# A change to a kernel

A Trainium2 kernel in raw Bass. Each change is traced through the code before it is run; then its result is given, and at the end why.

## The inputs

From the reference program:

~~~python
kernel_name = 'mk_conv_seq_d2_conv_nchw512_r2_c64233'
~~~

The reference program's inputs, by name, type and shape:

~~~text
x: float32 [8, 256, 48, 48]
L0_conv_Wk: float32 [256, 256]
L0_conv_bk: float32 [256]
L0_conv_Wq: float32 [256, 256]
L0_conv_bq: float32 [256]
L0_conv_Wv: float32 [256, 256]
L0_conv_bv: float32 [256]
L0_conv_Wp: float32 [256, 256]
L0_conv_bp: float32 [256]
L1_conv_w_qkv: float32 [768, 256]
L1_conv_w_dw: float32 [768, 1, 5, 5]
L1_conv_w_pw: float32 [96, 8, 8]
L1_conv_w_proj: float32 [256, 512]
L1_conv_bn_gamma: float32 [256]
L1_conv_bn_beta: float32 [256]
~~~

## The kernel

This version passes the check below. Parts that the changes do not touch are left out, as marked.

~~~python
from contextlib import ExitStack
import concourse.bass as bass
from concourse import mybir
from concourse.alu_op_type import AluOpType as ALU
ACT = mybir.ActivationFunctionType
F32 = mybir.dt.float32
F32R = mybir.dt.float32r
AX = mybir.AxisListType
P = 128
NIMG, C, H, W = 8, 256, 48, 48
HW = H * W
CT = C // P
CHUNK = 8 * W
NCH = HW // CHUNK
# ... lines 15 to 35 stand in the diff
def slot_of(product):
    _, source, half = PRODUCTS[product]
    return 2 * source + half
def wait_count(eng, sem, value):
    if isinstance(value, int) and value <= 0:
        return
    eng.wait_ge(sem, value)
def settle(eng, value):
    return value if isinstance(value, int) else eng.snap(value)
def image_of(array, i):
    return array[i] if isinstance(i, int) else array[bass.ds(i, 1)].rearrange("o p c t -> p (o c) t")
def cut(array, *shapes):
    pieces, first = [], 0
    for shape in shapes:
        size = 1
        for n in shape:
            size *= n
        names = "abc"[:len(shape)]
        pieces.append(array[:, first:first + size].rearrange(
            f"p ({' '.join(names)}) -> p {' '.join(names)}", **{k: n for k, n in zip(names, shape)}))
        first += size
    return pieces
def phase_l0(nc, dram, sem):
    with ExitStack() as ctx:
        def sb(name, shape, dtype=F32):
            return ctx.enter_context(nc.sbuf_tensor(name, shape, dtype))
        def ps(name, shape):
            return ctx.enter_context(nc.psum_tensor(name, shape, F32))
# ... lines 64 to 72 left out
        ident = sb("ident0", [P, P])
# ... lines 74 to 101 left out
        x_in, x_out = (x_in0, x_in1), (x_out0, x_out1)
        NW = 5
# ... lines 104 to 320 left out
            def image(n, par, nxt):
                for g in range(NPAIR):
                    pool.wait_ge(q_recip, n * NPAIR + g + 1)
                    qh = qs[:, g].rearrange("p t h d -> p (t h) d")
                    nc.gpsimd.tensor_tensor(qh, qh, qrc[:, g % 2].rearrange("p (h o) -> p h o", o=1).to_broadcast(
                        [P, 2 * HEADS0, HD0]), ALU.mult).then_inc(q_ready, 1)
                if nxt:
                    for s in range(PIECES):
                        low(n + 1, 1 - par, s)
# ... lines 330 to 337 left out
        def _(dve):
# ... lines 339 to 341 left out
            def image(n, par):
# ... lines 343 to 372 left out
                def add_x(g):
                    dve.wait_ge(x_filled, n * NPAIR + g + 1)
                    for m in range(CT):
                        xt = xs[:, par, m, g * PAIR:(g + 1) * PAIR]
                        last = nc.vector.scalar_tensor_tensor(out=xt, in0=kx[:, g % 2, m * PAIR:(m + 1) * PAIR],
# ... lines 378 to 396 left out
                nc.vector.tensor_tensor(ctxm[:], kx[:, 0, 0:CT * P].rearrange("p (h k) -> p h k", h=CT),
                                        mask32[:].rearrange("p (o k) -> p o k", o=1).to_broadcast([P, CT, P]),
                                        ALU.mult).then_inc(ctx_masked, 1)
# ... lines 400 to 416 left out
def phase_l1(nc, dram, sem, bnst, q, x1, work, early):
    with ExitStack() as ctx:
        def sb(name, shape, dtype=F32):
            return ctx.enter_context(nc.sbuf_tensor(name, shape, dtype))
        def ps(name, shape):
# ... lines 422 to 437 stand in the diff
        vkmT = sb("vkmT", [P, 2, P])
        dsel = sb("dsel", [P, 4, 2, 32])
# ... lines 440 to 519 stand in the diff
                sp.dma_start(y, dram["y"][n]).then_inc(loaded, 16)
                if x is not None:
                    sp.dma_start(x, dram["x1"][n]).then_inc(loaded, 16)
# ... lines 523 to 564 stand in the diff
                base = i * NTR + SEG[p]
                def step(g):
                    pe.wait_ge(tr_freed, base + g + 1)
# ... lines 568 to 589 stand in the diff
                            mm = nc.tensor.transpose(tr[:, g % 2, (2 * kv + t) * P:(2 * kv + t + 1) * P], src, ident[:])
                    mm.then_inc(tr_filled, 1)
                    if g >= 1:
                        step(g - 1)
                    if g == last:
                        step(g)
            def turn_product(i, p):
# ... lines 597 to 601 left out
                nc.tensor.transpose(ao[:, 0:P], vkm[:, p % 2, :], ident[:]).then_inc(sa_filled, 1)
            def project_product(i, p):
                pe.wait_ge(sa_freed, 4 * i + max(p + 1, 2))
                wait_count(pe, sb_freed, 4 * i + p)
                nc.tensor.matmul(ao[:, P:P + C], vkmT[:, p % 2, :], wproj[:, slot_of(p), :],
                                 start=True, stop=True, skip_group_check=True).then_inc(sb_filled, 1)
            def denominators(i, d):
# ... lines 609 to 620 stand in the diff
                                              skip_group_check=True)
                mm.then_inc(den_filled, 1)
            def attend(i, between):
                def group(*gs):
                    if between:
                        product(i + 1, 0, gs)
# ... lines 627 to 630 left out
                for c in range(NCH):
                    d = c // 2
                    if c % 2 == 0:
                        pe.wait_ge(rhi_ready, i * NDEN + d + 1)
                        pe.wait_ge(rlo_ready, i * NDEN + d + 1)
                    for j in range(4):
# ... lines 637 to 643 stand in the diff
                                         start=False, stop=True).then_inc(bc_filled, 1)
# ... lines 645 to 655 stand in the diff
                        if c >= chunks[0] + 2:
                            pe.wait_ge(y_freed, 2 * NCH * i + k - 3)
                        for j in range(4):
                            mm = nc.tensor.matmul(y_bank(k)[:, :CHUNK], mt[:, j, m * P:(m + 1) * P],
                                                  q[:, j, c * CHUNK:(c + 1) * CHUNK], start=(j == 0), stop=(j == 3))
                        mm.then_inc(y_filled, 1)
            def image(i, prev, nxt):
                for u in range(NU):
                    if u == 0 and prev:
# ... lines 665 to 683 stand in the diff
                        turn_product(i, 0)
                    if u == 2:
                        turn_product(i, 1)
                    if u == 3:
                        project_product(i, 0)
                        project_product(i, 1)
                    if u == 4:
                        project_product(i, 2)
                    if u == 5:
                        turn_product(i, 3)
                        project_product(i, 3)
# ... lines 695 to 701 stand in the diff
                image(i, True, True)
            image(NIMG - 1, True, False)
            attend(NIMG - 1, False)
            output(NIMG - 1, range(NCH), None)
# ... lines 706 to 716 stand in the diff
                        act.wait_ge(tr_filled, i * NTR + DG)
                    if u in (4, 5):
                        act.wait_ge(tr_filled, i * NTR + SEG[3])
# ... lines 720 to 751 stand in the diff
                base = i * NTR + SEG[p]
                for g in groups:
# ... lines 754 to 762 stand in the diff
                        act.wait_ge(vk_step, base + last + 1)
                        wait_count(act, dsel_ready, 4 * i + p - 1)
                        nc.scalar.copy(vkraw[:, p % 2, :], vk[:, 0:P + 1]).then_inc(vk_freed, 1)
            def attend(i, between):
                groups = ((0, 1), (2, 3), (4, 5, 6))
                for d in range(NDEN):
                    if between:
# ... lines 770 to 776 stand in the diff
                act.wait_ge(sa_filled, 4 * i + p + 1)
                nc.scalar.copy(vkmT[:, p % 2, :], ao[:, 0:P]).then_inc(sa_freed, 1)
            def project_product(i, p):
# ... lines 780 to 782 left out
                nc.scalar.copy(mt[:, slot_of(p), :], ao[:, P:P + C]).then_inc(sb_freed, 1)
            def output(i, chunks):
                for c in chunks:
                    for m in range(CT):
                        act.wait_ge(y_filled, 2 * NCH * i + 2 * c + 2)
                        nc.scalar.copy(q[:, 2 + m, c * CHUNK:(c + 1) * CHUNK], y_bank(2 * c + m)[:, :CHUNK]
                                       ).then_inc(y_freed, 1)
            def image(i, prev, nxt):
                for u in range(NU):
                    if u == 0 and prev:
# ... lines 793 to 811 stand in the diff
                        turn_product(i, 0)
                    if u == 2:
                        turn_product(i, 1)
# ... lines 815 to 826 left out
            act.wait_ge(w_in, 16 * NW)
            nc.scalar.copy(spread[:], spread_raw).then_inc(spread_ready, 1)
            image(0, False, True)
            with act.Fori(1, NIMG - 1) as i:
                image(i, True, True)
            image(NIMG - 1, True, False)
            attend(NIMG - 1, False)
# ... lines 834 to 839 stand in the diff
            def image(i):
                for p in range(4):
                    pool.wait_ge(vk_freed, 4 * i + p + 1)
                    if p >= 2:
                        pool.wait_ge(sa_filled, 4 * i + p - 1)
                    else:
                        wait_count(pool, sa_filled, 4 * i)
                    nc.gpsimd.tensor_tensor(vkm[:, p % 2, :], vkraw[:, p % 2, 0:P], mask8[:], ALU.mult).then_inc(vkm_ready, 1)
                    wait_count(pool, den_filled, NDEN * i)
                    nc.gpsimd.tensor_tensor(dsel[:, slot_of(p)].rearrange("p e h -> p (e h)"),
                                            headsel[:].rearrange("p e h -> p (e h)"),
                                            vkraw[:, p % 2, P:P + 1].to_broadcast([P, 64]), ALU.mult
                                            ).then_inc(dsel_ready, 1)
            def attend(i):
# ... lines 854 to 860 stand in the diff
                attend(i - 1)
                image(i)
            attend(NIMG - 1)
# ... lines 864 to 890 stand in the diff
            def attend(i):
                reciprocals(i, 0)
                for c in range(NCH):
                    if c % 2 == 0 and c // 2 + 1 < NDEN:
                        reciprocals(i, c // 2 + 1)
                    for j in range(4):
# ... lines 897 to 899 left out
                        nc.vector.tensor_tensor(qc, qc, bc_bank(j)[:, :CHUNK], ALU.mult).then_inc(bc_freed, 1)
            def statistics(i, chunks):
                for c in chunks:
                    for m in range(CT):
                        dve.wait_ge(y_freed, 2 * NCH * i + 2 * c + m + 1)
                        nc.vector.bn_stats(bnst_at(i, m, c), q[:, 2 + m, c * CHUNK:(c + 1) * CHUNK]).then_inc(bn_done, 1)
            def bnst_at(i, m, c):
                if isinstance(i, int):
# ... lines 908 to 923 stand in the diff
            attend(NIMG - 1)
            statistics(NIMG - 1, range(NCH))
def phase_out(nc, dram, sem, bnst, q, x1, early):
    with ExitStack() as ctx:
        def sb(name, shape):
            return ctx.enter_context(nc.sbuf_tensor(name, shape, F32))
# ... lines 930 to 944 left out
        NB = len(buffers)
# ... lines 946 to 965 left out
        def _(act):
# ... lines 967 to 969 left out
            for k in range(NIMG):
# ... lines 971 to 973 left out
                for m in range(CT):
                    last = nc.scalar.activation(y[:, m], y[:, m], ACT.Identity, bias=sh[:, m:m + 1], scale=sc[:, m:m + 1])
                last.then_inc(scaled, 1)
        @block.vector
        def _(dve):
# ... lines 979 to 996 left out
            for k in range(NIMG):
                y, x, _ = buffers[k % NB]
                dve.wait_ge(scaled, k + 1)
                nc.vector.tensor_tensor(y, y, x, ALU.add).then_inc(summed, 1)
def build(nc, dram):
    with ExitStack() as ctx:
        def sem(name):
            return ctx.enter_context(nc.semaphore(name))
        bnst = ctx.enter_context(nc.sbuf_tensor("bnst", [P, CT, NIMG, NCH, 6], F32))
# ... lines 1006 to 1012 stand in the diff
        phase_l1(nc, dram, sem, bnst, q, x1, work, early)
        phase_out(nc, dram, sem, bnst, q, x1, early)
def layouts(inputs):
    import numpy as np
    a = {n: np.ascontiguousarray(v) for n, v in inputs.items()}
# ... lines 1018 to 1024 stand in the diff
    out["bqv"] = np.broadcast_to(np.stack([a["L0_conv_bq"], a["L0_conv_bv"]]), (P, 2, C))
    out["bkp"] = np.stack([columns(a["L0_conv_bk"], CT), columns(a["L0_conv_bp"], CT)], 1)
    rows = np.array([[3 * DIM * h + DIM * PARTS[u] + d for h in range(16 * HALVES[u], 16 * HALVES[u] + 16)
                      for d in range(DIM)] for u in range(NU)])
    wq = a["L1_conv_w_qkv"][rows]
# ... lines 1030 to 1045 stand in the diff
    out["mask32"] = (k[:, None] // HD0 == k[None] // HD0).astype(np.float32)
    out["mask8"] = (k[:, None] // DIM == k[None] // DIM).astype(np.float32)
    head = 16 * np.arange(2)[None, :, None] + k[:, None, None] // DIM
    out["headsel"] = (head == np.arange(32)[None, None]).astype(np.float32)
    j = np.arange(4)
    row, half = k[:, None, None, None], 16 * np.arange(2)[None, :, None, None]
# ... lines 1052 to 1054 left out
def kernel(**inputs):
# ... lines 1056 to 1058 left out
    nc = _bacc.Bacc("TRN2", target_bir_lowering=False, num_devices=1)
    arrays, dram = {}, {}
    for name, a in layouts(inputs).items():
        arrays[f"in_{name}"] = a
# ... lines 1063 to 1070 stand in the diff
~~~

## The check

Each version is built for the chip and then run in the instruction-level simulator with its race detector on. The run must end, and the outputs must be finite and agree with the reference within bounds. A version can fail by a data race, a semaphore race, a deadlock, NaN or inf, wrong values, a read of memory that it has not written, or a refusal by the build. The simulator fills memory that was never written with NaN and refuses most reads of bytes that still belong to an earlier tile.

## Change 1, to the kernel above

~~~diff
--- before.py
+++ after.py
@@ -15,21 +15,25 @@
 HEADS0, HD0 = 8, 32
 PAIR = 2 * P
 NPAIR = HW // PAIR
-DIM, SCALE5, PAD = 8, 5, 2
-HP, WP = H + 2 * PAD, W + 2 * PAD
+DIM, SCALE5 = 8, 5
 NU = 6
 PARTS = (1, 2, 1, 2, 0, 0)
 HALVES = (0, 0, 1, 1, 0, 1)
 EPS_ATT, EPS_BN = 1e-15, 1e-5
-DY_PE = 3
-NSH = 4
-HALF = H // 2
-RROWS = HALF + DY_PE - 1
-DVE_TAPS = [(dy, dx) for dy in range(SCALE5) for dx in range(SCALE5) if not (dy < DY_PE and dx < NSH)]
-NT = len(DVE_TAPS)
-DG, AG = 10, HW // (2 * P)
-DFIRST = PAD * WP - (DG * 2 * P - H * WP) // 2
-assert DFIRST >= 0 and DFIRST + DG * 2 * P <= HP * WP and DFIRST + DG * 2 * P >= (PAD + H) * WP
+NG = 8
+PY, PX = H // 2, W // 4
+PLANE = PY * PX
+ROW = PX + 1
+PADDED = (PY + 1) * ROW
+COLUMNS = (2, 3, 0, 1)
+NB = 16
+HB = NB // 2
+KROWS = 3
+OUTS = DIM * NG
+WINDOW = PY * ROW
+DT, AG = -(-NG * PADDED // P), HW // (2 * P)
+DG = -(-DT // 2)
+QPAD = DT * P
 PRODUCTS = ((0, 0, 0), (0, 1, 0), (2, 0, 1), (2, 1, 1))
 SEG = (0, DG, DG + AG, 2 * DG + AG)
 NTR = 2 * (DG + AG)
@@ -422,16 +426,15 @@
             return ctx.enter_context(nc.psum_tensor(name, shape, F32))
         wqkv = sb("wqkv", [P, CT, NU, P])
         wproj = sb("wproj", [P, 4, C])
-        pwbd = sb("pwbd", [P, NU, P])
-        dws = sb("dws", [P, NU, SCALE5 * SCALE5])
-        pw4 = sb("pw4", [P, NU * 4, 32])
-        dw4 = sb("dw4", [P, NU * 4, DY_PE])
-        w4 = sb("w4", [P, NU * 4, DY_PE, 32])
+        pwe = sb("pwe", [P, NU, NB, DIM])
+        dwe = sb("dwe", [P, NU, NB, KROWS, NG])
+        wc = sb("wc", [P, NB, KROWS, DIM, NG])
         ident = sb("ident1", [P, P])
         mask8 = sb("mask8", [P, P])
         headsel = sb("headsel", [P, 2, 32])
         spread = sb("spread", [P, 2, 4, P], F32R)
-        rep, kva, qpad, acc = cut(work, (2, 4, RROWS * WP), (2, HW), (2, HP * WP + NSH), (2, HW))
+        qpad, rep, kva, rcp, stage = cut(work, (2, QPAD), (2, NB * PADDED + ROW), (2, HW), (2 * CHUNK,),
+                                         (2, HB // 2, PLANE))
         kvT = sb("kvT", [P, 2, 2, 2, P + 1])
         vkraw = sb("vkraw", [P, 2, P + 1])
         vkm = sb("vkm", [P, 2, P])
@@ -440,80 +443,106 @@
         mt = sb("mt1", [P, 4, C])
         rhi = sb("rhi", [P, 2, CHUNK], F32R)
         rlo = sb("rlo", [P, 2, CHUNK], F32R)
-        rcp = acc[:, 1]
         pj = ps("pj", [P, 2, 512])
         cv = ps("cv", [P, 2, 512])
         tr = ps("tr", [P, 2, 512])
         vk = ps("vk", [P, 512])
         ao = ps("ao", [P, 512])
-        (w_in, w_first, x_in, zeroed, ones_set, w4_ready, pj_filled, pj_freed, rep_in0, rep_in1, tap_done,
-         cv_filled, cv_freed, tr_filled, tr_freed, vk_step, vk_freed,
+        (w_in, w_first, x_in, zeroed, ones_set, wc_ready, pj_filled, pj_freed, rep_in0, rep_in1,
+         padded_out0, padded_out1, cv_filled, cv_freed, lay_stored0, lay_stored1, lay_done0, lay_done1, tr_filled, tr_freed, vk_step, vk_freed,
          vkm_ready, dsel_ready, sa_filled, sa_freed, sb_filled, sb_freed, den_filled, den_freed, r_ready,
          bc_filled, bc_freed, q_copied, rhi_ready, rlo_ready, spread_ready, y_filled, y_freed, bn_done, y_out) = (
             sem(f"l1_{n}") for n in (
-                "w_in w_first x_in zeroed ones_set w4_ready pj_filled pj_freed rep_in0 rep_in1 tap_done "
-                "cv_filled cv_freed tr_filled tr_freed vk_step vk_freed "
+                "w_in w_first x_in zeroed ones_set wc_ready pj_filled pj_freed rep_in0 rep_in1 "
+                "padded_out0 padded_out1 cv_filled cv_freed lay_stored0 lay_stored1 lay_done0 lay_done1 tr_filled tr_freed vk_step vk_freed "
                 "vkm_ready dsel_ready sa_filled sa_freed sb_filled sb_freed den_filled den_freed r_ready "
                 "bc_filled bc_freed q_copied rhi_ready rlo_ready spread_ready y_filled y_freed bn_done y_out").split())
-        rep_in = (rep_in0, rep_in1)
-        NFIRST, NW = 4, 6
+        rep_in, padded_out = (rep_in0, rep_in1), (padded_out0, padded_out1)
+        lay_stored, lay_done = (lay_stored0, lay_stored1), (lay_done0, lay_done1)
+        NFIRST, NW = 3, 5
         NDEN = NCH // 2
-        Y_CHUNKS = {0: (0, 1), 2: (2, 3), 3: (4, 5)}
-        spread_raw = acc[:, 1, 0:8 * P].rearrange("p (c j h) -> p c j h", c=2, j=4)
-        def padded(b):
-            return qpad[:, b, 0:HP * WP].rearrange("p (r c) -> p r c", r=HP)
+        NREP, NLAY = 2 * 16, 16
+        Y_CHUNKS = {0: (0, 1), 1: (2, 3), 3: (4, 5)}
+        spread_raw = stage.rearrange("p h j n -> p (h j n)")[:, 0:8 * P].rearrange("p (c j h) -> p c j h", c=2, j=4)
+        def inner(b, plane):
+            first = plane * PADDED + ROW
+            return qpad[:, b, first:first + WINDOW].rearrange("p (r c) -> p r c", c=ROW)[
+                :, :, (0 if plane % 4 >= 2 else 1):(PX if plane % 4 >= 2 else PX + 1)]
+        def reps_at(i, u):
+            return (NU // 2 * i + u // 2 + 1) * NREP
+        def laid_at(i, u):
+            return (NU * i + u + 1) * NLAY
+        def tiles_of(p, g):
+            return range(min(2, DT - 2 * g) if PRODUCTS[p][1] == 0 else 2)
         def bc_bank(j):
             return (pj if j < 2 else cv)[:, j % 2]
         def y_bank(k):
             return (tr if k % 4 < 2 else cv)[:, k % 2]
-        def shares(groups):
-            return [range(groups * c // NCH, groups * (c + 1) // NCH) for c in range(NCH)]
+        def shares(groups, first, last):
+            return [range(groups * max(0, min(c, last) - first) // (last - first),
+                          groups * max(0, min(c + 1, last) - first) // (last - first)) for c in range(NG)]
         def unit_at(i, u):
             return (i, u) if u < NU else (i + 1, u - NU)
         block = ctx.enter_context(nc.Block())
         @block.sync
         def _(sp):
-            for dst, name in ((wqkv, "wqkv"), (dws, "dws"), (pw4, "pw4"), (dw4, "dw4")):
+            for dst, name in ((wqkv, "wqkv"), (pwe, "pwe"), (dwe, "dwe")):
                 sp.dma_start(dst[:], dram[name]).then_inc(w_first, 16)
             sp.dma_start(x1[:], dram["x1"][0]).then_inc(x_in, 16)
             sp.dma_start(spread_raw, dram["spread"]).then_inc(w_in, 16)
-            for dst, name in ((wproj, "wproj"), (pwbd, "pwbd"), (ident, "ident"), (mask8, "mask8"),
-                              (headsel, "headsel")):
+            for dst, name in ((wproj, "wproj"), (ident, "ident"), (mask8, "mask8"), (headsel, "headsel")):
                 sp.dma_start(dst[:], dram[name]).then_inc(w_in, 16)
+            def replicate(i, u):
+                n = NU // 2 * i + u // 2
+                sp.wait_ge(pj_freed, i * (NU * NG) + (u + 1) * NG)
+                wait_count(sp, rep_in[u % 2], n * NREP)
+                sp.dma_start(dram["padded"][u % 2].rearrange("g (c l) n -> (g c) (l n)", c=DIM),
+                             qpad[:, u % 2, 0:NG * PADDED]).then_inc(padded_out[u % 2], 16)
+                sp.wait_ge(padded_out[u % 2], (n + 1) * 16)
+                wait_count(sp, cv_filled, i * (NU * NG) + (u - 1) * NG)
+                for s in range(2):
+                    sp.dma_start(rep[64 * s:64 * s + 64, u % 2, 0:NB * PADDED].rearrange("p (g n) -> p g n", g=NB)[
+                        :, :, 0:PADDED - s], dram["padded"][u % 2].rearrange("g q n -> q g n")[:, :, s:PADDED]
+                    ).then_inc(rep_in[u % 2], 16)
+            def lay_out(i, u):
+                part, half = PARTS[u], HALVES[u]
+                dst = kva[:, part - 1] if part else q[:, 2 + half]
+                for h in range(2):
+                    sp.wait_ge(cv_freed, i * (NU * NG) + u * NG + 4 * (h + 1))
+                    wait_count(sp, lay_done[h], laid_at(i, u - 1))
+                    sp.dma_start(dram["phases"][4 * h:4 * h + 4].rearrange("j p n -> p j n"), stage[:, h]
+                                 ).then_inc(lay_stored[h], 16)
+                if part:
+                    wait_count(sp, tr_filled, i * NTR + (SEG[2] if u >= 2 else 0))
+                else:
+                    wait_count(sp, y_out, 16 * len(Y_CHUNKS) * i)
+                    wait_count(sp, bn_done, 2 * NCH * i)
+                for h in range(2):
+                    sp.wait_ge(lay_stored[h], laid_at(i, u))
+                    sp.dma_start(dst[64 * h:64 * h + 64], dram["phases"][4 * h:4 * h + 4].rearrange(
+                        "j (k o) n -> (j k) (o n)", o=NG)).then_inc(lay_done[h], 16)
             def image(i, nxt):
                 for u in range(NU):
-                    v_proj = settle(sp, i * (NU * NCH) + (u + 1) * NCH)
-                    v_half = [settle(sp, (NU * i + u - 1) * NCH + 3 * (h + 1))
-                              for h in range(2)]
-                    if u - 2 in Y_CHUNKS and not (isinstance(i, int) and i == 0):
-                        chunks = Y_CHUNKS[u - 2]
-                        v_y = settle(sp, 2 * NCH * (i - 1) + 2 * (chunks[-1] + 1))
-                        at = settle(sp, i - 1)
-                        sp.wait_ge(y_freed, v_y)
-                        store_y(at, chunks)
-                    if u == NU - 1 and nxt:
-                        v_x = settle(sp, i * (NU * NCH) + NU * NCH)
-                        at = settle(sp, i + 1)
-                        sp.wait_ge(pj_filled, v_x)
-                        sp.dma_start(x1[:], image_of(dram["x1"], at)).then_inc(x_in, 16)
-                    sp.wait_ge(pj_freed, v_proj)
-                    for h in range(2):
-                        wait_count(sp, cv_filled, v_half[h])
-                        for b in range(4):
-                            for s in range(NSH):
-                                first = h * HALF * WP + s
-                                sp.dma_start(rep[32 * s:32 * s + 32, h, b, :],
-                                             qpad[32 * b:32 * b + 32, u % 2, first:first + RROWS * WP]
-                                             ).then_inc(rep_in[h], 16)
+                    lay_out(i, u)
+                    if u + 2 < NU or nxt:
+                        replicate(*unit_at(i, u + 2))
+                    if u in Y_CHUNKS and i:
+                        sp.wait_ge(y_freed, 2 * NCH * (i - 1) + 2 * (Y_CHUNKS[u][-1] + 1))
+                        store_y(i - 1, Y_CHUNKS[u])
+                    if u == 3 and nxt:
+                        sp.wait_ge(pj_filled, i * (NU * NG) + NU * NG)
+                        sp.dma_start(x1[:], dram["x1"][i + 1]).then_inc(x_in, 16)
             def store_y(at, chunks):
                 span = slice(chunks[0] * CHUNK, (chunks[-1] + 1) * CHUNK)
                 sp.dma_start(image_of(dram["y"], at)[:, :, span], q[:, 2:4, span]).then_inc(y_out, 16)
-            image(0, True)
-            with sp.Fori(1, NIMG - 1) as i:
-                image(i, True)
-            image(NIMG - 1, False)
+            replicate(0, 0)
+            replicate(0, 1)
+            for i in range(NIMG):
+                image(i, i + 1 < NIMG)
             sp.wait_ge(y_out, 16 * len(Y_CHUNKS) * (NIMG - 1))
-            sp.wait_ge(cv_filled, NIMG * NU * NCH)
+            sp.wait_ge(cv_filled, NIMG * NU * NG)
+            for h in range(2):
+                sp.wait_ge(lay_done[h], laid_at(NIMG - 1, NU - 1))
             sp.wait_ge(tr_filled, NIMG * NTR)
             sp.wait_ge(q_copied, 2 * NIMG)
             for n, (y, x, loaded) in enumerate(early):
@@ -523,42 +552,37 @@
         @block.tensor
         def _(pe):
             pe.wait_ge(w_first, 16 * NFIRST)
-            def project(i, u, chunks=range(NCH)):
+            def project(i, u, chunks=range(NG)):
                 if u == 0:
                     pe.wait_ge(x_in, 16 * i + 16)
                 for c in chunks:
-                    g = i * (NU * NCH) + u * NCH + c
+                    g = i * (NU * NG) + u * NG + c
                     wait_count(pe, pj_freed, g - 1)
                     if u == 2 and c == 0:
                         wait_count(pe, bc_freed, 4 * NCH * i)
                     for kc in range(CT):
-                        mm = nc.tensor.matmul(pj[:, c % 2, :CHUNK], wqkv[:, kc, u, :],
-                                              x1[:, kc, c * CHUNK:(c + 1) * CHUNK],
+                        mm = nc.tensor.matmul(pj[:, c % 2, :PLANE], wqkv[:, kc, u, :],
+                                              x1[:, kc, c * PLANE:(c + 1) * PLANE],
                                               start=(kc == 0), stop=(kc == CT - 1))
                     mm.then_inc(pj_filled, 1)
-            def convolve(i, u, chunks=range(NCH)):
-                for c in chunks:
-                    half, row = c // (NCH // 2), 8 * (c % (NCH // 2))
-                    if c % (NCH // 2) == 0:
-                        pe.wait_ge(rep_in[half], (i * NU + u + 1) * (16 * 16))
-                    wait_count(pe, cv_freed, i * (NU * NCH) + u * NCH + c - 1)
-                    if u == 0 and c == 0:
-                        wait_count(pe, bc_freed, 4 * NCH * i)
-                    if 1 <= u <= 3 and c == 0:
-                        wait_count(pe, y_freed, 2 * NCH * i - (4 if u == 3 else 8))
-                    if u == 4 and c == 0:
-                        wait_count(pe, y_freed, 2 * NCH * i)
-                    for b in range(4):
-                        taps = rep[:, half, b, :].rearrange("p (r c) -> p r c", c=WP)
-                        for dy in range(DY_PE):
-                            nc.tensor.matmul(cv[32 * b:32 * b + 32, c % 2, :CHUNK], w4[:, 4 * u + b, dy, :],
-                                             taps[:, row + dy:row + dy + 8, 0:W],
-                                             start=(dy == 0), stop=False, skip_group_check=True)
-                    if c == 0:
-                        pe.wait_ge(tap_done, (i * NU + u + 1) * NT)
-                    mm = nc.tensor.matmul(cv[:, c % 2, :CHUNK], pwbd[:, u, :], acc[:, u % 2, c * CHUNK:(c + 1) * CHUNK],
-                                          start=False, stop=True, skip_group_check=True)
-                    mm.then_inc(cv_filled, 1)
+            def convolve(i, u, j):
+                if j == 0:
+                    pe.wait_ge(rep_in[u % 2], reps_at(i, u))
+                if j % 4 == 0:
+                    pe.wait_ge(wc_ready, 2 * (i * NU + u) + j // 4 + 1)
+                wait_count(pe, cv_freed, i * (NU * NG) + u * NG + j - 1)
+                if u == 0 and j == 0:
+                    wait_count(pe, bc_freed, 4 * NCH * i)
+                if 1 <= u <= 4 and j == 0:
+                    wait_count(pe, y_freed, 2 * NCH * i - (8, 4, 4, 0)[u - 1])
+                for dy in range(KROWS):
+                    for b in range(2):
+                        first = (2 * j + b) * PADDED + dy * ROW
+                        window = rep[:, u % 2, first:first + WINDOW].rearrange("p (r c) -> p r c", c=ROW)[:, :, 0:PX]
+                        mm = nc.tensor.matmul(cv[64 * b:64 * b + 64, j % 2, :PLANE],
+                                              wc[:, 2 * j + b, dy].rearrange("p c o -> p (c o)"), window,
+                                              start=(dy == 0), stop=(dy == KROWS - 1), skip_group_check=True)
+                mm.then_inc(cv_filled, 1)
             def product(i, p, groups):
                 u, source, half = PRODUCTS[p]
                 last = (DG if source == 0 else AG) - 1
@@ -568,22 +592,23 @@
                     if g == 0:
                         wait_count(pe, vk_freed, i * 4 + p)
                         pe.wait_ge(ones_set, 1)
-                    for t in range(2):
+                    for t in tiles_of(p, g):
                         mm = nc.tensor.matmul(vk[:, 0:P + 1], kvT[:, g % 2, 0, t, 0:P], kvT[:, g % 2, 1, t, :],
-                                              start=(g == 0 and t == 0), stop=(g == last and t == 1))
+                                              start=(g == 0 and t == 0), stop=(g == last and t == tiles_of(p, g)[-1]))
                     mm.then_inc(vk_step, 1)
                 for g in groups:
                     if g == 0 and source == 0:
-                        pe.wait_ge(pj_freed, i * (NU * NCH) + (u + 2) * NCH)
+                        pe.wait_ge(pj_freed, i * (NU * NG) + (u + 2) * NG)
                     if g == 0 and source == 1:
-                        pe.wait_ge(cv_freed, i * (NU * NCH) + (u + 2) * NCH)
+                        for h in range(2):
+                            pe.wait_ge(lay_done[h], laid_at(i, u + 1))
                     wait_count(pe, tr_freed, base + (g - 1 if g >= 2 else 0))
                     if g == 0 and p:
-                        wait_count(pe, y_freed, 2 * NCH * i - (8 if p < 3 else 0))
-                    for t in range(2):
+                        wait_count(pe, y_freed, 2 * NCH * i - (4 if p < 3 else 0))
+                    for t in tiles_of(p, g):
                         for kv in range(2):
                             if source == 0:
-                                first = DFIRST + (2 * g + t) * P
+                                first = (2 * g + t) * P
                                 src = qpad[:, kv, first:first + P]
                             else:
                                 src = kva[:, kv, (2 * g + t) * P:(2 * g + t + 1) * P]
@@ -609,12 +634,14 @@
                 if d == 0:
                     pe.wait_ge(sb_freed, 4 * i + 4)
                     pe.wait_ge(dsel_ready, 4 * i + 4)
-                    pe.wait_ge(cv_freed, (i + 1) * NU * NCH)
+                    pe.wait_ge(cv_freed, (i + 1) * NU * NG)
+                    for h in range(2):
+                        pe.wait_ge(lay_done[h], laid_at(i, NU - 1))
                     pe.wait_ge(q_copied, 2 * (i + 1))
                 else:
                     pe.wait_ge(den_freed, i * NDEN + d)
-                for j in range(4):
-                    for e in range(2):
+                for e in range(2):
+                    for j in range(4):
                         c = 2 * d + e
                         mm = nc.tensor.matmul(ao[32 * j:32 * j + 32, 0:CHUNK], dsel[:, j, e, :],
                                               q[:, j, c * CHUNK:(c + 1) * CHUNK], start=(e == 0), stop=(e == 1),
@@ -637,7 +664,7 @@
                         if c >= 1:
                             pe.wait_ge(bc_freed, 4 * NCH * i + 4 * c + j - 3)
                         elif j == 0 and between:
-                            pe.wait_ge(pj_freed, (i + 1) * (NU * NCH) + 2 * NCH)
+                            pe.wait_ge(pj_freed, (i + 1) * (NU * NG) + 2 * NG)
                         nc.tensor.matmul(bc_bank(j)[:, :CHUNK], spread[:, c % 2, j, :], rhi[:, d % 2, :],
                                          start=True, stop=False)
                         nc.tensor.matmul(bc_bank(j)[:, :CHUNK], spread[:, c % 2, j, :], rlo[:, d % 2, :],
@@ -645,11 +672,12 @@
                     if c == 0:
                         denominators(i, 2)
                     group(c + 4)
+                group(*range(NCH + 4, DG))
             def output(i, chunks, u):
                 pe.wait_ge(bc_freed, 4 * NCH * (i + 1))
                 if u is not None:
                     pe.wait_ge(tr_freed, (i + 1) * NTR + (DG if u == 0 else SEG[3]))
-                    pe.wait_ge(cv_freed, (i + 1) * (NU * NCH) + (u + 1) * NCH)
+                    pe.wait_ge(cv_freed, (i + 1) * (NU * NG) + (u + 1) * NG)
                 for c in chunks:
                     for m in range(CT):
                         k = 2 * c + m
@@ -665,19 +693,18 @@
                         attend(i - 1, True)
                     elif u == 0:
                         product(i, 0, range(DG))
-                    for c in range(NCH):
-                        convolve(i, u, [c])
+                    for j in range(NG):
+                        convolve(i, u, j)
                         if u == 2:
-                            product(i, 2, shares(DG)[c])
-                        if u == 5:
-                            product(i, 3, shares(AG)[c])
+                            product(i, 1, shares(AG, 0, 4)[j])
+                            product(i, 2, shares(DG, 4, 8)[j])
+                        if u == 4:
+                            product(i, 3, shares(AG, 0, 8)[j])
                     if u == 4:
                         turn_product(i, 2)
-                    for c in range(NCH):
+                    for c in range(NG):
                         if u + 2 < NU or nxt:
                             project(*unit_at(i, u + 2), [c])
-                        if u == 1:
-                            product(i, 1, shares(AG)[c])
                     if u in Y_CHUNKS and prev:
                         output(i - 1, Y_CHUNKS[u], u)
                     if u == 1:
@@ -695,7 +722,6 @@
             project(0, 0)
             project(0, 1)
             pe.wait_ge(w_in, 16 * NW)
-            pe.wait_ge(w4_ready, 1)
             pe.wait_ge(spread_ready, 1)
             image(0, False, True)
             with pe.Fori(1, NIMG - 1) as i:
@@ -706,11 +732,9 @@
         @block.scalar
         def _(act):
             act.wait_ge(zeroed, 1)
-            def project(i, u, chunks=range(NCH)):
+            def project(i, u, chunks=range(NG)):
                 if chunks[0] == 0 and not (isinstance(i, int) and i == 0 and u < 2):
-                    act.wait_ge(tap_done, (i * NU + u - 1) * NT)
-                    for h in range(2):
-                        act.wait_ge(rep_in[h], (i * NU + u - 1) * 256)
+                    act.wait_ge(rep_in[u % 2], (NU // 2 * i + u // 2) * NREP)
                     if u in (0, 1):
                         act.wait_ge(tr_filled, i * NTR - AG)
                     if u in (2, 3):
@@ -720,32 +744,25 @@
                     if u == 0 or u == 1:
                         wait_count(act, q_copied, 2 * (i - 1) + u + 1)
                 for c in chunks:
-                    act.wait_ge(pj_filled, i * (NU * NCH) + u * NCH + c + 1)
-                    src = pj[:, c % 2, :CHUNK]
-                    dst = padded(u % 2)[:, PAD + 8 * c:PAD + 8 * c + 8, PAD:PAD + W]
-                    nc.scalar.copy(dst, src.rearrange("p (r c) -> p r c", c=W)).then_inc(pj_freed, 1)
+                    act.wait_ge(pj_filled, i * (NU * NG) + u * NG + c + 1)
+                    nc.scalar.copy(inner(u % 2, c), pj[:, c % 2, :PLANE].rearrange("p (r c) -> p r c", c=PX)
+                                   ).then_inc(pj_freed, 1)
             def copy_queries(i, u):
-                act.wait_ge(pj_freed, i * (NU * NCH) + (u + 1) * NCH)
+                act.wait_ge(pj_freed, i * (NU * NG) + (u + 1) * NG)
                 wait_count(act, y_filled, 2 * NCH * i)
-                nc.scalar.activation(q[:, HALVES[u]].rearrange("p (r c) -> p r c", c=W),
-                                     padded(u % 2)[:, PAD:PAD + H, PAD:PAD + W], ACT.Relu).then_inc(q_copied, 1)
-            def convolve(i, u, chunks=range(NCH)):
-                if chunks[0] == 0:
-                    if u < 4:
-                        wait_count(act, tr_filled, i * NTR + (SEG[2] if u >= 2 else 0))
-                    else:
-                        wait_count(act, y_out, 16 * len(Y_CHUNKS) * i)
-                for c in chunks:
-                    if u == 4:
-                        wait_count(act, bn_done, 2 * NCH * (i - 1) + 2 * c + 2)
-                    act.wait_ge(cv_filled, i * (NU * NCH) + u * NCH + c + 1)
-                    span = slice(c * CHUNK, (c + 1) * CHUNK)
-                    if PARTS[u] == 0:
-                        dst = q[:, 2 + HALVES[u], span]
-                    else:
-                        dst = kva[:, PARTS[u] - 1, span]
-                    nc.scalar.activation(dst, cv[:, c % 2, :CHUNK], ACT.Copy if PARTS[u] == 2 else ACT.Relu
-                                         ).then_inc(cv_freed, 1)
+                for l in range(0, NG, 2):
+                    first = l * PADDED + ROW + (0 if l % 4 >= 2 else 1)
+                    pair = qpad[:, u % 2, first:first + 2 * PADDED].rearrange("p (l n) -> p l n", l=2)[:, :, 0:WINDOW]
+                    op = nc.scalar.activation(
+                        q[:, HALVES[u], l * PLANE:(l + 2) * PLANE].rearrange("p (l r c) -> p l r c", l=2, r=PY),
+                        pair.rearrange("p l (r c) -> p l r c", c=ROW)[:, :, :, 0:PX], ACT.Relu)
+                op.then_inc(q_copied, 1)
+            def convolve(i, u, j):
+                if j % 4 == 0:
+                    wait_count(act, lay_stored[j // 4], laid_at(i, u - 1))
+                act.wait_ge(cv_filled, i * (NU * NG) + u * NG + j + 1)
+                nc.scalar.activation(stage[:, j // 4, j % 4], cv[:, j % 2, :PLANE], ACT.Copy if PARTS[u] == 2 else ACT.Relu
+                                     ).then_inc(cv_freed, 1)
             def product(i, p, groups):
                 _, source, _ = PRODUCTS[p]
                 last = (DG if source == 0 else AG) - 1
@@ -754,9 +771,10 @@
                     act.wait_ge(tr_filled, base + g + 1)
                     wait_count(act, vk_step, base + (g - 1 if g >= 2 else 0))
                     bank = tr[:, g % 2, :].rearrange("p (x t c) -> p x t c", x=2, t=2)
+                    n = len(tiles_of(p, g))
                     if source == 0:
-                        nc.scalar.activation(kvT[:, g % 2, 0, :, 0:P], bank[:, 0], ACT.Relu)
-                        nc.scalar.copy(kvT[:, g % 2, 1, :, 0:P], bank[:, 1]).then_inc(tr_freed, 1)
+                        nc.scalar.activation(kvT[:, g % 2, 0, 0:n, 0:P], bank[:, 0, 0:n], ACT.Relu)
+                        nc.scalar.copy(kvT[:, g % 2, 1, 0:n, 0:P], bank[:, 1, 0:n]).then_inc(tr_freed, 1)
                     else:
                         nc.scalar.copy(kvT[:, g % 2, :, :, 0:P], bank).then_inc(tr_freed, 1)
                     if g == last:
@@ -770,7 +788,7 @@
                         product(i + 1, 0, groups[d])
                     act.wait_ge(r_ready, i * NDEN + d + 1)
                     wait_count(act, bc_filled, 4 * NCH * i + (8 if d == 2 else 0))
-                    nc.scalar.copy(rhi[:, d % 2, :], rcp[:, d * CHUNK:(d + 1) * CHUNK]).then_inc(rhi_ready, 1)
+                    nc.scalar.copy(rhi[:, d % 2, :], rcp[:, (d % 2) * CHUNK:(d % 2 + 1) * CHUNK]).then_inc(rhi_ready, 1)
                 if between:
                     product(i + 1, 0, range(groups[-1][-1] + 1, DG))
             def turn_product(i, p):
@@ -793,19 +811,18 @@
                         attend(i - 1, True)
                     elif u == 0:
                         product(i, 0, range(DG))
-                    for c in range(NCH):
-                        convolve(i, u, [c])
+                    for j in range(NG):
+                        convolve(i, u, j)
                         if u == 2:
-                            product(i, 2, shares(DG)[c])
-                        if u == 5:
-                            product(i, 3, shares(AG)[c])
+                            product(i, 1, shares(AG, 0, 4)[j])
+                            product(i, 2, shares(DG, 4, 8)[j])
+                        if u == 4:
+                            product(i, 3, shares(AG, 0, 8)[j])
                     if u == 4:
                         turn_product(i, 2)
-                    for c in range(NCH):
+                    for c in range(NG):
                         if u + 2 < NU or nxt:
                             project(*unit_at(i, u + 2), [c])
-                        if u == 1:
-                            product(i, 1, shares(AG)[c])
                     if u in Y_CHUNKS and prev:
                         output(i - 1, Y_CHUNKS[u])
                     if u == 1:
@@ -834,6 +851,7 @@
             output(NIMG - 1, range(NCH))
         @block.gpsimd
         def _(pool):
+            nc.gpsimd.memset(rep[:, :, NB * PADDED:], 0.0)
             nc.gpsimd.memset(qpad[:], 0.0).then_inc(zeroed, 1)
             nc.gpsimd.memset(kvT[:, :, 1, :, P:P + 1], 1.0).then_inc(ones_set, 1)
             pool.wait_ge(w_in, 16 * NW)
@@ -854,7 +872,7 @@
                 for d in range(NDEN):
                     pool.wait_ge(rhi_ready, i * NDEN + d + 1)
                     wait_count(pool, bc_filled, 4 * NCH * i + (8 if d == 2 else 0))
-                    nc.gpsimd.tensor_tensor(rlo[:, d % 2, :], rcp[:, d * CHUNK:(d + 1) * CHUNK],
+                    nc.gpsimd.tensor_tensor(rlo[:, d % 2, :], rcp[:, (d % 2) * CHUNK:(d % 2 + 1) * CHUNK],
                                             rhi[:, d % 2, :].bitcast(F32), ALU.subtract).then_inc(rlo_ready, 1)
             image(0)
             with pool.Fori(1, NIMG) as i:
@@ -864,27 +882,21 @@
         @block.vector
         def _(dve):
             dve.wait_ge(w_first, 16 * NFIRST)
-            nc.vector.tensor_tensor(w4[:], pw4[:].rearrange("p b (o c) -> p b o c", o=1).to_broadcast([P, NU * 4, DY_PE, 32]),
-                                    dw4[:].rearrange("p b (r o) -> p b r o", o=1).to_broadcast([P, NU * 4, DY_PE, 32]),
-                                    ALU.mult).then_inc(w4_ready, 1)
-            def taps(i, u, between=None):
-                dve.wait_ge(pj_freed, i * (NU * NCH) + (u + 1) * NCH)
-                wait_count(dve, cv_filled, (i * NU + u - 1) * NCH)
-                a = acc[:, u % 2].rearrange("p (r c) -> p r c", c=W)
-                for k, (dy, dx) in enumerate(DVE_TAPS):
-                    if between and k == NT // 3:
-                        between()
-                    src = padded(u % 2)[:, dy:dy + H, dx:dx + W]
-                    w = dws[:, u, SCALE5 * dy + dx:SCALE5 * dy + dx + 1]
-                    if k == 0:
-                        op = nc.vector.tensor_scalar(a, src, w, None, ALU.mult)
-                    else:
-                        dve.wait_ge(tap_done, (i * NU + u) * NT + k)
-                        op = nc.vector.scalar_tensor_tensor(out=a, in0=src, scalar=w, in1=a, op0=ALU.mult, op1=ALU.add)
-                    op.then_inc(tap_done, 1)
+            def weights(i, u):
+                for h in range(2):
+                    blocks = slice(HB * h, HB * h + HB)
+                    wait_count(dve, cv_filled, i * (NU * NG) + (u - 1) * NG + 4 * (h + 1))
+                    for dy in range(KROWS):
+                        op = nc.vector.tensor_tensor(
+                            wc[:, blocks, dy],
+                            pwe[:, u, blocks].rearrange("p g (c o) -> p g c o", o=1).to_broadcast([P, HB, DIM, NG]),
+                            dwe[:, u, blocks, dy].rearrange("p g (c o) -> p g c o", c=1).to_broadcast([P, HB, DIM, NG]),
+                            ALU.mult)
+                    op.then_inc(wc_ready, 1)
             def reciprocals(i, d):
                 dve.wait_ge(den_filled, i * NDEN + d + 1)
-                r = rcp[:, d * CHUNK:(d + 1) * CHUNK]
+                wait_count(dve, rlo_ready, i * NDEN + (1 if d == 2 else 0))
+                r = rcp[:, (d % 2) * CHUNK:(d % 2 + 1) * CHUNK]
                 nc.vector.tensor_scalar(r, ao[:, 0:CHUNK], EPS_ATT, None, ALU.add).then_inc(den_freed, 1)
                 dve.wait_ge(den_freed, i * NDEN + d + 1)
                 nc.vector.reciprocal(r, r).then_inc(r_ready, 1)
@@ -908,16 +920,13 @@
                     return bnst[:, m, i, c, :]
                 return bnst[:, m, bass.ds(i, 1), c, :].rearrange("p o s -> p (o s)")
             def image(i, prev):
-                taps(i, 0)
+                weights(i, 0)
                 if prev:
                     attend(i - 1)
-                if not prev:
-                    dve.wait_ge(spread_ready, 1)
                 for u in range(1, NU):
-                    if prev and u - 2 in Y_CHUNKS:
-                        taps(i, u, lambda: statistics(i - 1, Y_CHUNKS[u - 2]))
-                    else:
-                        taps(i, u)
+                    weights(i, u)
+                    if prev and u - 1 in Y_CHUNKS:
+                        statistics(i - 1, Y_CHUNKS[u - 1])
             image(0, False)
             with dve.Fori(1, NIMG) as i:
                 image(i, True)
@@ -1006,7 +1015,7 @@
         phase_l0(nc, dram, sem)
         q = ctx.enter_context(nc.sbuf_tensor("q", [P, 4, HW], F32))
         x1 = ctx.enter_context(nc.sbuf_tensor("x1", [P, CT, HW], F32))
-        work = ctx.enter_context(nc.sbuf_tensor("work", [P, 2 * 4 * RROWS * WP + 4 * HW + 2 * (HP * WP + NSH)], F32))
+        work = ctx.enter_context(nc.sbuf_tensor("work", [P, 2 * QPAD + 2 * (NB * PADDED + ROW) + 2 * HW + 2 * CHUNK + HB * PLANE], F32))
         parts = cut(work, *[(CT, HW)] * 5)
         early = ((parts[0], parts[1], sem("out_load1")), (parts[2], parts[3], sem("out_load2")),
                  (parts[4], None, sem("out_load3")))
@@ -1018,7 +1027,8 @@
     def columns(v, parts):
         return v.reshape(parts, P).T
     out = {}
-    out["x"] = a["x"].reshape(NIMG, CT, P, HW).transpose(0, 2, 1, 3)
+    x = a["x"].reshape(NIMG, CT, P, PY, 2, PX, 4)[..., list(COLUMNS)]
+    out["x"] = x.transpose(0, 2, 1, 4, 6, 3, 5).reshape(NIMG, P, CT, HW)
     wkqv = np.concatenate([a["L0_conv_Wk"].T, a["L0_conv_Wq"].T, a["L0_conv_Wv"].T], 1)
     out["wkqv"] = wkqv.reshape(CT, P, 3 * C).transpose(1, 0, 2)
     out["wp"] = a["L0_conv_Wp"].T.reshape(CT, P, C).transpose(1, 0, 2)
@@ -1030,16 +1040,19 @@
     out["wqkv"] = wq.transpose(2, 0, 1).reshape(CT, P, NU, P).transpose(1, 0, 2, 3)
     out["wproj"] = a["L1_conv_w_proj"].T.reshape(4, P, C).transpose(1, 0, 2)
     pw = a["L1_conv_w_pw"][rows[:, ::DIM] // DIM]
-    bd = np.zeros((NU, P, P), pw.dtype)
-    for g in range(16):
-        bd[:, 8 * g:8 * g + 8, 8 * g:8 * g + 8] = pw[:, g].transpose(0, 2, 1)
-    out["pwbd"] = bd.transpose(1, 0, 2)
-    blocks = np.stack([bd[:, 32 * b:32 * b + 32, 32 * b:32 * b + 32] for b in range(4)], 1)
-    out["pw4"] = np.tile(blocks.reshape(NU * 4, 32, 32).transpose(1, 0, 2), (NSH, 1, 1))
-    dw = a["L1_conv_w_dw"].reshape(-1, SCALE5, SCALE5)[rows]
-    out["dws"] = dw.reshape(NU, P, SCALE5 * SCALE5).transpose(1, 0, 2)
-    stack = dw[:, :, :DY_PE, :NSH].reshape(NU, 4, 32, DY_PE, NSH)
-    out["dw4"] = stack.transpose(4, 2, 0, 1, 3).reshape(P, NU * 4, DY_PE)
+    out["pwe"] = np.broadcast_to(pw.transpose(3, 0, 1, 2)[None, :, None], (2, DIM, NG, NU, NB, DIM)).reshape(P, NU, NB, DIM)
+    dw = a["L1_conv_w_dw"].reshape(-1, SCALE5, SCALE5)[rows].reshape(NU, NB, DIM, SCALE5, SCALE5)
+    dwe = np.zeros((2, DIM, 2, 4, NU, NB, KROWS, 2, 4), dw.dtype)
+    for s in range(2):
+        for ry in range(2):
+            for xi in range(4):
+                for k in range(KROWS):
+                    for r in range(2):
+                        for xo in range(4):
+                            dy, dx = 2 * k + ry - r, 4 * s + xi - COLUMNS[xo]
+                            if 0 <= dy < SCALE5 and 0 <= dx < SCALE5:
+                                dwe[s, :, ry, xi, :, :, k, r, xo] = dw[:, :, :, dy, dx].transpose(2, 0, 1)
+    out["dwe"] = dwe.reshape(P, NU, NB, KROWS, NG)
     out["gb"] = np.stack([columns(a["L1_conv_bn_gamma"], CT), columns(a["L1_conv_bn_beta"], CT)], 1)
     k = np.arange(P)
     out["ident"] = np.eye(P, dtype=np.float32)
@@ -1063,8 +1076,11 @@
         dram[name] = nc.dram_tensor(f"in_{name}", a.shape, mybir.dt.from_np(a.dtype), kind="ExternalInput").ap()
     for name in ("x1", "y"):
         dram[name] = nc.dram_tensor(f"scratch_{name}", (NIMG, P, CT, HW), F32).ap()
+    dram["padded"] = nc.dram_tensor("scratch_padded", (2, NB, DIM * NG, PADDED), F32).ap()
+    dram["phases"] = nc.dram_tensor("scratch_phases", (NG, P, PLANE), F32).ap()
     dram["out"] = nc.dram_tensor("out_0", (NIMG, P, CT, HW), F32, kind="ExternalOutput").ap()
     build(nc, dram)
     r = _run(nc, [arrays], core_ids=[0])
     got = r.results[0]["out_0"]
-    return _np.ascontiguousarray(got.transpose(0, 2, 1, 3)).reshape(NIMG, C, H, W)
+    got = got.reshape(NIMG, P, CT, 2, 4, PY, PX)[:, :, :, :, [COLUMNS.index(k) for k in range(4)]]
+    return _np.ascontiguousarray(got.transpose(0, 2, 1, 5, 3, 6, 4)).reshape(NIMG, C, H, W)
~~~

### Trace

**Step 1. The diff, in order.**
- Constants: PY=24, PX=12, PLANE=288, ROW=13, PADDED=325, WINDOW=312, NB=16, KROWS=3, DT=21, DG=11, AG=9, QPAD=2688. Hence SEG=(0,11,20,31) and NTR=40.
- SBUF: `pwe`, `dwe`, `wc` replace `pwbd`, `dws`, `pw4`, `dw4`, `w4`. `work` is cut into `qpad, rep, kva, rcp, stage`.
- Semaphores: `padded_out*`, `lay_stored*`, `lay_done*`, `wc_ready` are new; `tap_done` goes. NW=5, NFIRST=3. `Y_CHUNKS` keys move from 0, 2, 3 to 0, 1, 3.
- SP: `replicate` and `lay_out` through DRAM, with a Python loop over images.
- PE: `project` in planes, `convolve` with 64-column tiles, a short last group in `product`, `denominators` reordered, product 1 moved from u=1 to u=2 and product 3 from u=5 to u=4.
- ACT: `inner` writes, `stage` writes, matching product moves. Pool: memset of the `rep` tail. DVE: `weights` replaces `taps`; `rcp` has two slots.
- Host: permuted pixels, new weight layouts, two DRAM scratch tensors.

**Step 2. Space.** `work` is 2·2688+2·5213+4608+768+2304 = 23482 floats, 93928 bytes. Adding q 36864, x1 18432, bnst 2304, wqkv 6144, wproj 4096, pwe 3072, dwe 9216, wc 12288, ident and mask8 1024, headsel 256, spread 4096, kvT 4128, vkraw 1032, vkm, vkmT and dsel 3072, mt 4096, rhi and rlo 6144 gives 210192 bytes. The Trainium skill's SBUF page gives about 208 KiB usable, so about 2,600 bytes remain. `early` needs 23040 of the 23482 floats. PSUM is 2+2+2+1+1 = 8 banks, unchanged.

**Step 3. Convolution geometry.** Does the two-shift scheme hit the right pixels? Slots 0 and 1 hold columns 2 and 3 at position px+1; slots 2 and 3 hold columns 0 and 1 at px. Reading position px+s gives X' = 4px+4s+xi-2 in both cases, so dx = 4s+xi-COLUMNS[xo], the host's formula. Rows give dy = 2k+ry-r, also as written. Partition s·64+c·8+l matches `"g (c l) n -> (g c) (l n)"`.

**Step 4. Unwritten reads in `rep`.** For s=1 the element at 324 of each block is not written. The window keeps `[:, :, 0:PX]`, and 324 is row 24, column 12, so it is skipped. Block 15 with dy=2 reaches 15·325+26+312 = 5213, ending in the 13 tail elements set by `memset(rep[:, :, NB * PADDED:], 0.0)`. Pool raises `zeroed` on the following memset over the same cores' partitions, and ACT waits on it before any projection.

**Step 5. DRAM scratch and `stage`.** Is `padded` overwritten while being read? `wait_count(sp, rep_in[u % 2], n * NREP)` waits for both earlier reads of that parity (2·16 each). `rep` is refilled only after cv_filled reaches i·48+(u-1)·8, the end of unit u-2. `phases` is rewritten after `lay_done[h]` at laid_at(i,u-1), and read after `lay_stored[h]`. ACT rewrites `stage` after `lay_stored`. `spread_raw` lies in `stage`; the first `stage` write waits cv_filled, and PE passed `pe.wait_ge(spread_ready, 1)` before that convolution.

**Step 6. Operands.** `cv[64 * b:64 * b + 64, j % 2, :PLANE]` starts at partitions 0 and 64, and 288 columns fit a bank. The two b groups are in different quadrants, so one `start` does not clear the other's bits. `wc[:, blocks, dy]` and both broadcasts are [P,8,8,8]. The last `copy_queries` pair ends at 6·325+13+650 = 2613, under 2688.

**Step 7. `rcp` with two slots.** d=2 reuses slot 0. DVE waits `rlo_ready` at 3i+1, and Pool raises it only after `rhi_ready`, so both readers of d=0 are done. It closes without a cycle, since neither reader for d=0 needs d=2.

**Step 8. Image 0.** Product 0 covers g=0..10, the last with one tile. At u=2, `shares(AG, 0, 4)` runs all nine groups of product 1 over j=0..3, and `shares(DG, 4, 8)` runs product 2 over j=4..7. Product 1 waits `lay_done` at laid_at(0,1), issued by SP in `lay_out(0,1)`. `lay_out(0,2)` waits tr_filled ≥ 20, supplied by product 1. Product 3 follows at u=4. tr_freed ends at 40. `prev` is False, so `output` is not called here.

**Step 9. Image 1, first trip of `pe.Fori(1, NIMG - 1)`.** At u=0, `attend(0, True)` runs `product(i + 1, 0, gs)`, including `group(*range(NCH + 4, DG))`, g=10. tr_filled and then tr_freed reach 40+11 = 51. `output(0, (0, 1), 0)` waits tr_freed ≥ 40+DG = 51, met.

At u=1 the convolve loop contains no product: products 1 and 2 stand under `if u == 2:`. The old `if u == 1: product(i, 1, ...)` in the projection loop is deleted. Then `if u in Y_CHUNKS and prev:` is true, because key 1 is new. `output(0, (2, 3), 1)` executes the unchanged line `pe.wait_ge(tr_freed, (i + 1) * NTR + (DG if u == 0 else SEG[3]))`, with its i=0: the value is 40+31 = 71.

**Step 10. Can tr_freed reach 71 there?** Its printed increments are in ACT's `product`, one per group, each behind `act.wait_ge(tr_filled, base + g + 1)`. tr_filled is raised by PE's `product`, and PE's next call is at u=2, behind the blocked wait on the same in-order stream. ACT likewise has no product at u=1. The count stays at 51. Before the change, key 2 put this wait after products 1 and 2, at exactly SEG[3]; now it comes one unit early.

The neighbouring waits agree with u=1 coming first: `(8, 4, 4, 0)[u - 1]` and `4 if p < 3` both expect the second output before products 1 and 2. Only the `SEG[3]` term was left behind. ACT then stops on y_filled, DVE on y_freed, and SP on later counts.

**Step 11. Weighing.** Space, geometry, DRAM reuse and `rcp` close. The wait for 71 against a maximum of 51 is certain on every schedule, in image 1 at u=1. The tight SBUF total and some race in image 0 are rivals to come earlier, and neither was found. The forecast is a deadlock on PE.

Verdict before the run: it deadlocks (chance of passing: 3 in 100).

### Result

The version deadlocked.

~~~text
DeadlockException: Deadlock detected!
simulate(): machine quiescent with 7 timeline(s) still parked — deadlock:
  Core 0: ACT waits for PE, PE waits for ACT.
  The program has branches, so an instruction said to be still to come may never run.
  Core 0: ACT is stuck at I-9425 (TensorCopy, kernel.py:806): l1_y_filled (Sem178) is 4 and must be >= 6. PE I-6615 (Matmult, kernel.py:687) adds 1 on each pass of its loop, and PE is stuck in that loop at I-6758; 35 more instructions would add to it.
  Core 0: PE is stuck at I-6758 (EventSemaphore, just before kernel.py:687): l1_tr_freed (Sem160) is 51 and must be >= 71. ACT I-9165 (TensorCopy, kernel.py:777) adds 1 on each pass of its loop, and ACT is stuck in that loop at I-9425; 79 more instructions would add to it.
  Core 0: DVE is stuck at I-11101 (FusedRegOps, just before kernel.py:917): l1_y_freed (Sem179) is 4 and must be >= 5. ACT I-9341 (TensorCopy, kernel.py:806) adds 1 on each pass of its loop, and ACT is stuck in that loop at I-9425; 35 more instructions would add to it.
  Core 0: SP is stuck at I-4497 (DMACopy, kernel.py:537): l1_y_freed (Sem179) is 4 and must be >= 8. ACT I-9341 (TensorCopy, kernel.py:806) adds 1 on each pass of its loop, and ACT is stuck in that loop at I-9425; 35 more instructions would add to it.
  Core 0: PL is stuck at I-10397 (EventSemaphore, just before kernel.py:865): l1_vk_freed (Sem162) is 5 and must be >= 6. ACT I-9255 (TensorCopy, kernel.py:783) adds 1 on each pass of its loop, and ACT is stuck in that loop at I-9425; 7 more instructions would add to it.
~~~

## Trying a fix

Steps 9 and 10 found it: PE's `l1_tr_freed` at 51, needing 71, is `SEG[3]` demanded by `output(0, (2, 3), 1)`. ACT's `l1_y_filled` of 4 follows. Unit 1 needs only product 0's `DG` groups; unit 3 still needs `SEG[3]`.

~~~diff
--- before.py
+++ after.py
@@ -677,5 +677,5 @@
                 pe.wait_ge(bc_freed, 4 * NCH * (i + 1))
                 if u is not None:
-                    pe.wait_ge(tr_freed, (i + 1) * NTR + (DG if u == 0 else SEG[3]))
+                    pe.wait_ge(tr_freed, (i + 1) * NTR + (DG if u < 2 else SEG[3]))
                     pe.wait_ge(cv_freed, (i + 1) * (NU * NG) + (u + 1) * NG)
                 for c in chunks:
~~~

Unit 1 now waits for 51, already reached. Its reuse of the `tr` banks is covered by `convolve` at u=1, which waits for `y_freed` at 12·i-8, all four outputs of unit 0; product 1 then waits for 12·i-4. Unit 3 keeps 71. The risk is a fault hidden in later images, such as the `q` rewrite or left-out waits; the counts through unit 5 appear to close. Chance of passing: 85 in 100.

The patched version failed with a data race.

~~~text
RaceCondition: Single-core race (core 0)
WRITE(work) without proper synchronization with prior op WRITE(work) that updates out_load3 to 16, but this WRITE only waited on out_load3 >= 0. The prior op is SDMA packets on HWDGE queue of SP (qSPDynamicHW) engines 0,1,2,3,4,5,6,7,8,9,10,11,12,13,14,15 (#402 on engine 0).
Prior Instruction I-5278 :  SP DMACopy out=[dt.float32@work_set+18432:[[23482, 128], [1, 4608]]] in=[dt.float32@scratch_y_set+1179648:[[4608, 128], [1, 4608]]] queue=qSPDynamicHW mode=Copy oob_is_err=True cce_op=AluOpType.bypass single_packet=False ant_dge_precooked=True  update:S[out_load3]+=16
[cut]
~~~

### A second try, on top of the first

The deadlock is gone; a race that it hid shows. I-5278 is SP's third `early` load, signalled on `out_load3`, into `work` floats 18432 to 23040. The later write's own name is cut. The new `cut` order puts `rcp` at 20410 to 21178, inside that span; formerly `rcp = acc[:, 1]` began at 23144, past the loads. DVE's `reciprocals` in `attend(NIMG - 1)` write it, and ACT and Pool read it, yet SP's waits before the loads cover `cv_filled`, `lay_done`, `tr_filled` and `q_copied` only. The third load must follow the last use: `rlo_ready` at `NIMG * NDEN`, which Pool raises after ACT's `rhi_ready`. The first two loads end at 18432 and need nothing. Moving `rcp` clear would enlarge `work`; the wait takes no space.

~~~diff
--- before.py
+++ after.py
@@ -547,4 +547,6 @@
             sp.wait_ge(q_copied, 2 * NIMG)
             for n, (y, x, loaded) in enumerate(early):
+                if x is None:
+                    sp.wait_ge(rlo_ready, NIMG * NDEN)
                 sp.dma_start(y, dram["y"][n]).then_inc(loaded, 16)
                 if x is not None:
~~~

Three rises of `rlo_ready` per image reach 24, so the wait ends. The last of them follows every write and read of both `rcp` slots. Nothing in the final `attend` or `output` needs SP again, since all `lay_done` counts were already met, so no cycle forms. The remaining risk is that the cut message named another writer, or that the output phase hides a fault; the other regions of `work` appear covered. Chance of passing: 86 in 100.

The patched version passed the check.

The deadlock and the race are both gone in the simulator; the patched version was not run on a chip. Both hunks cure their faults. The third load now waits for the last use of `rcp` and can still overlap the rest of the last `attend`; the first two are ordered as before. In the second cause, "`cv_filled`, `lay_done`, `tr_filled` and `q_copied` only" is false: SP also waits for `y_out` there, which does not cover `rcp` either. That the later writer is DVE's `reciprocals` follows from the printed code: SP's waits cover every other printed write of `phase_l1` to those floats. The forecast that no cycle forms rested in part on lines left out of `attend`; the run ended, so they form none.

## Why change 1 failed

The rule comes from the code: a wait can pass only if neither the increments it needs nor any work that those increments wait for lies behind it on the same in-order stream. Here the increments are on ACT, but they wait for `tr_filled` from PE's products behind the wait. Before the change, key 2 put the second output after products 1 and 2, when the count was exactly its `SEG[3]`.

The second rule concerns reuse: a DMA into reused bytes must be ordered after the last earlier write and read of them, here by a wait on a semaphore. Before the change the place of `rcp`, beyond the `early` loads, made such a wait unnecessary.

A chip would hang on the first fault too, as the Trainium skill's debugging page says of unsatisfiable semaphore waits.

The trace in hindsight. The forecast was right. Steps 9 and 10 decided it: 71 wanted, 51 reachable. Step 11 is false in "Space, geometry, DRAM reuse and `rcp` close". Step 7 ordered the two `rcp` slots among their own users but did not set them against the `early` loads, and step 2 held the 23040 but tested only the size. The deadlock hid that overlap; the first try's run reported a race there, and the patched version, with its wait for `rlo_ready`, passed.

To carry over. When a change moves a wait, or the work that raises its count, recompute the wait at its new place against the increments that can come without anything behind it. When a shared buffer is cut anew, check each piece against later aliases such as the `early` loads.
